# A change to a kernel

A Trainium2 kernel in Tile. Each change is traced through the code before it is run; then its result is given, and at the end why.

## The kernel

This version passes the check below. Parts that the changes do not touch are left out, as marked.

~~~python
from contextlib import ExitStack
import numpy as np
import concourse.bass as bass
import concourse.tile as tile
from concourse import mybir
from concourse._compat import with_exitstack
F32 = mybir.dt.float32
AF = mybir.ActivationFunctionType
ALU = mybir.AluOpType
AX = mybir.AxisListType
PSUM = bass.MemoryType.PSUM
C = 96
HW = 64
L = HW * HW
UPS = 2 * HW
HB = 3
DI = 2 * C
NS = 16
ND = 4
RANK = 6
T = 1024
NT = L // T
NQ = 4
QT = T // NQ
TB = 512
# ... lines 26 to 42 stand in the diff
        return t
    w1t_s = load(w1t, "w1t_s")
    b1_s = load(b1, "b1_s")
    up_s = load(up, "up_s")
    down_s = load(down, "down_s")
    ident_s = load(ident, "ident_s")
    gmask_s = load(gmask, "gmask_s")
    bumps_s = load(bumps, "bumps_s")
    convb_s = load(convb, "convb_s")
    xpt_s = load(xpt, "xpt_s")
    dtw_s = load(dtw, "dtw_s")
    fold_s = load(fold, "fold_s")
    a_s = load(alog, "a_s")
    pmat_s = load(pmat, "pmat_s")
    zwt_s = const.tile([C, DI], F32, name="zwt_s")
    nc.sync.dma_start(out=zwt_s, in_=inpt[:, DI:2 * DI])
# ... lines 59 to 62 left out
    eps_n = const.tile([128, 1], F32, name="eps_n")
    nc.gpsimd.memset(eps_n, NEPS)
    mean_s = const.tile([128, 1], F32, name="mean_s")
    nc.gpsimd.memset(mean_s, 1.0 / DI)
    w2c_s = const.tile([128, HB, C], F32, name="w2c_s")
    mt_s = const.tile([C, C], F32, name="mt_s")
    cb_s = const.tile([C, 1], F32, name="cb_s")
    wtap_s = const.tile([C, 9, DI], F32, name="wtap_s")
    pd_s = const.tile([128, 2, DI], F32, name="pd_s")
    ow_s = const.tile([128, 2, C], F32, name="ow_s")
    ob_s = const.tile([128, 2, C], F32, name="ob_s")
    with tc.tile_pool(name="setup", bufs=1) as sp, tc.tile_pool(name="setup_ps", bufs=1, space=PSUM) as spp:
# ... lines 75 to 95 left out
        for j in range(HB):
            nc.tensor.matmul(cb_ps, lhsT=w2_r[:, j, :], rhs=cv[:, j:j + 1], start=(j == 0), stop=(j == HB - 1))
        nc.vector.tensor_add(cb_s, cb_ps, b2_r)
        inx = sp.tile([C, DI], F32, name="inx")
        nc.sync.dma_start(out=inx, in_=inpt[:, 0:DI])
        cw = sp.tile([C, 9, DI], F32, name="cw")
# ... lines 102 to 104 left out
        nc.scalar.activation(a_s, a_s, AF.Exp)
        nc.vector.tensor_scalar(a_s, a_s, -1.0, None, ALU.mult)
        dsk_r = sp.tile([128, 2, ND], F32, name="dsk_r")
        nc.sync.dma_start(out=dsk_r, in_=dsk)
        dsum = sp.tile([128, 2], F32, name="dsum")
        nc.vector.tensor_reduce(dsum, dsk_r, AX.X, ALU.add)
        nc.vector.memset(dsum[0:64, 1:2], 1.0)
        on_r = sp.tile([128, 2, 2], F32, name="on_r")
        nc.sync.dma_start(out=on_r[:, :, 0], in_=onw)
        nc.sync.dma_start(out=on_r[:, :, 1], in_=onb)
        op_r = sp.tile([128, 2, C], F32, name="op_r")
        nc.sync.dma_start(out=op_r, in_=opt)
        for i in range(2):
# ... lines 118 to 140 stand in the diff
        s = small.tile([C, 8], F32, name="gs")
        for t in range(8):
            junk = piece([C, TB], "junk")
            nc.scalar.activation(junk, xt[:, TB * t:TB * t + TB], AF.Identity, accum_out=s[:, t:t + 1])
            if t % 2:
                yield
        yield
        m_ps = bank([C, 8], "m_ps")
        nc.tensor.matmul(m_ps, lhsT=gmask_s, rhs=s, start=True, stop=True)
        yield
# ... lines 151 to 157 stand in the diff
            nc.scalar.activation(
                junk, xt[:, TB * t:TB * t + TB], AF.Square, bias=nmean, accum_out=s2[:, t:t + 1]
            )
            if t % 2:
                yield
        yield
        v_ps = bank([C, 8], "v_ps")
        nc.tensor.matmul(v_ps, lhsT=gmask_s, rhs=s2, start=True, stop=True)
# ... lines 166 to 286 stand in the diff
            nc.scalar.activation(
                xgp[:, 8 * t + 1:8 * t + 9, 1:HW + 1],
# ... lines 289 to 297 stand in the diff
                    dy, dx = divmod(tap, 3)
                    nc.tensor.matmul(
# ... lines 300 to 305 stand in the diff
                nc.tensor.matmul(
# ... lines 307 to 358 stand in the diff
                for i, (w, of) in enumerate(((pmat_s[:, 0, oc], y0), (pd_s[:, 0, oc], u0), (pd_s[:, 1, oc], yu))):
# ... lines 360 to 366 stand in the diff
                        rhs=ycol[i].rearrange("c (w h) -> c h w", h=HW)[:, 8 * t:8 * t + 8, :],
                        start=False, stop=(i == 1),
# ... lines 369 to 399 stand in the diff
                nc.scalar.activation(o[:, m, :], o_ps[:, m, :], AF.Identity, scale=r[:, m:m + 1])
            e_ps = bank([128, 4, C], "oe_ps")
            for m in range(4):
                px = slice(128 * m, 128 * m + 128)
# ... lines 404 to 416 stand in the diff
            cp = es.enter_context(tc.tile_pool(name="sc_bc", bufs=5))
            p3 = es.enter_context(tc.tile_pool(name="sc_3", bufs=3))
# ... lines 419 to 441 stand in the diff
                    yield
# ... lines 443 to 456 stand in the diff
                        nc.scalar.activation(e, e, AF.Exp, scale=-1.0)
                        yield
# ... lines 459 to 464 stand in the diff
                        nc.vector.tensor_sub(s, d, s)
                        yield
                        dtu = pj.tile([128, TB], F32, name="dtu")
# ... lines 468 to 475 stand in the diff
                for what in ("dtu", "delta"):
                    t = p3.tile([128, T], F32, name=what)
                    nc.sync.dma_start(
                        out=t, in_=ctx[what][v][32 * (s0 + e):32 * (s0 + e) + 32, :].unsqueeze(1).to_broadcast(
                            [32, NQ, T]
                        )
                    )
                    got.append(t)
                return got
            def fetch_bc(ctx, r, j):
                got = []
                for what in range(2):
                    t = cp.tile([128, T], F32, name="bt" if what == 0 else "ct")
                    first = NS * what + NQ * j
                    nc.sync.dma_start(
                        out=t, in_=ctx["rows"][r, first:first + NQ, :].unsqueeze(0).to_broadcast([32, NQ, T])
                    )
                    got.append(t)
                return got
            ypart = {}
            def fetch_y0(lc, bi):
                y0 = yp.tile([128, 2 * QT], F32, name="y0")
# ... lines 498 to 503 stand in the diff
            bc = {(0, j): fetch_bc(ctxs[0], 0, j) for j in range(NQ)}
            ops = {(0, e): fetch(ctxs[0], 0, e) for e in range(2)}
            y0s, states, ys = {}, [None] * len(blocks), {}
# ... lines 507 to 513 stand in the diff
                da = aps.tile([128, T], F32, name="da")
                nc.scalar.activation(da, ops[n // NQ, e][1], AF.Exp, scale=a_s[:, k, g, units[n][2]:units[n][2] + 1])
                das[n, e] = da
            def drive(n, e):
                b = p3.tile([128, T], F32, name="b")
                nc.gpsimd.tensor_mul(b, ops[n // NQ, e][0], bc[blocks[units[n][1]][2], units[n][2]][0])
# ... lines 520 to 541 stand in the diff
                if j == 0 and pair == 1:
                    nc.tensor.matmul(
                        y.rearrange("p e t -> p (e t)"), lhsT=ident_s, rhs=y0s.pop((lc, bi)), start=True,
                        stop=False, skip_group_check=True,
                    )
                for e in range(2):
                    hc = hcs.pop((n, e))
                    for q in range(NQ):
                        nc.tensor.matmul(
                            y[32 * q:32 * q + 32, e, :], lhsT=fold_s, rhs=hc[:, QT * q:QT * q + QT],
                            start=(pair == 0 and j == 0 and e == 0), stop=(j == NQ - 1), skip_group_check=True,
# ... lines 553 to 562 stand in the diff
                    nc.sync.dma_start(out=part, in_=yt.rearrange("p e t -> p (e t)"))
                else:
                    g = s0 if v < 2 else 4
# ... lines 566 to 639 stand in the diff
                    bc[0, j] = fetch_bc(ctxs[st + 1], 0, j)
# ... lines 641 to 663 stand in the diff
    r[:lo] = 1.0
    r[n - lo + 1:] = 1.0
    r[lo] = r[n - lo] = edge
    k = np.arange(n)
    return (np.cos(2 * np.pi * (np.outer(k, k) % n) / n) @ r) / n
def _constants():
    p, j = np.arange(UPS)[:, None], np.arange(HW)[None, :]
    up = 2.0 * _low_pass(UPS, 1.0)[(p - 2 * j) % UPS]
    down = _low_pass(UPS, 0.5)[(2 * j - p) % UPS]
    c = np.arange(C)
    p128, c32 = np.arange(128), np.arange(32)
    bumps = np.zeros((128, 1))
    bumps[[2 * NS + RANK, 64 + 2 * NS + RANK]] = 1.0
    made = {
        "up": np.concatenate([up.T, up.T]),
        "down": down,
        "fold": p128[:, None] // NQ == c32[None, :],
        "ident": np.eye(128),
        "gmask": (c[:, None] // 3 == c[None, :] // 3) / (3.0 * L),
        "pmat": _blocks(np.eye(DI) - 1.0 / DI),
        "bumps": bumps,
    }
    return {k: np.ascontiguousarray(v, dtype=np.float32) for k, v in made.items()}
def _blocks(a):
    return np.stack([a[0:128], np.concatenate([a[128:], a[128:]])], axis=1)
def _layout(i):
    xpt = np.zeros((128, 2, 3, 128), np.float32)
    dtw = np.zeros((128, 2, 3, 128), np.float32)
    xw = i["L1_conv_x_proj_weight"]
    for k in range(ND):
        p, o = k // 2, 64 * (k % 2)
        rows = np.concatenate([xw[k, RANK:], xw[k, :RANK]]).T
        xpt[:, p, k % 2, o:o + 2 * NS + RANK] = rows[0:128]
        xpt[o:o + 64, p, 2, o:o + 2 * NS + RANK] = rows[128:]
        steps = np.concatenate([i["L1_conv_dt_projs_weight"][k].T, i["L1_conv_dt_projs_bias"][k][None, :]])
        at = slice(o + 2 * NS, o + 2 * NS + RANK + 1)
        dtw[at, p, k % 2, :] = steps[:, 0:128]
        dtw[at, p, 2, o:o + 64] = steps[:, 128:]
    alog = i["L1_conv_A_logs"].reshape(ND, DI // 32, 32, NQ, NQ).transpose(2, 4, 0, 1, 3)
# ... lines 703 to 709 stand in the diff
        "w2t": w2.T.reshape(HB, 128, C).swapaxes(0, 1),
        "b2": i["L0_conv_b2"].reshape(C, 1),
        "coef": i["L0_conv_coef"].reshape(HB, 128, 3).swapaxes(0, 1),
        "inpt": i["L1_conv_in_proj_w"].T,
        "convw": i["L1_conv_conv_w"].reshape(DI, 9).T,
# ... lines 715 to 717 left out
        "alog": alog.reshape(128, ND, DI // 32, NQ),
        "dsk": _blocks(i["L1_conv_Ds"].reshape(ND, DI).T),
        "onw": _blocks(i["L1_conv_out_norm_w"]),
        "onb": _blocks(i["L1_conv_out_norm_b"]),
        "opt": _blocks(i["L1_conv_out_proj_w"].T),
    }
    return {k: np.ascontiguousarray(v) for k, v in laid.items()}
def kernel(**inputs):
# ... lines 726 to 742 stand in the diff
~~~

## The check

Each version is built for the chip and then run in the instruction-level simulator with its race detector on. The run must end, and the outputs must be finite and agree with the reference within bounds. A version can fail by a data race, a semaphore race, a deadlock, NaN or inf, wrong values, a read of memory that it has not written, or a refusal by the build. The simulator fills memory that was never written with NaN and refuses most reads of bytes that still belong to an earlier tile. Tile gives a tile its slot at its first write; tiles of one tag take their slots in the order in which the code first writes them, while other ready work may be reordered; a deadlock over slots is found when the kernel is built.

## Change 1, to the kernel above

~~~diff
--- before.py
+++ after.py
@@ -26,17 +26,20 @@
 GEPS = 1e-5
 NEPS = 1e-5
 BOTH = "natural_log_exp_and_others"
-SLICES = 470
+POS = 3 * 8 * 6 * NQ
+SLICES = 490
+PSLICES = 52
 @with_exitstack
 def tile_two_blocks(
     ctx: ExitStack, tc: tile.TileContext,
     x, w1, w1t, b1, w2t, b2, coef, inpt, convw, convb, xpt, dtw, alog, dsk, onw, onb, opt,
-    up, down, fold, ident, gmask, pmat, bumps, out, xs_d, z_d, x1_d, y_d,
+    up, down, fold, ident, gmask, pmat, bumps, out,
 ):
     nc = tc.nc
-    B = x.shape[0] - 1
+    B = x.shape[0]
     const = ctx.enter_context(tc.tile_pool(name="const", bufs=1))
     dram = ctx.enter_context(tc.tile_pool(name="dram", bufs=2, space=bass.MemoryType.DRAM))
+    dimg = ctx.enter_context(tc.tile_pool(name="dimg", bufs=3, space=bass.MemoryType.DRAM))
     def load(src, name):
         t = const.tile(list(src.shape), F32, name=name)
         nc.sync.dma_start(out=t, in_=src)
@@ -118,23 +121,14 @@
             nc.vector.tensor_scalar(pd_s[:, i, :], pmat_s[:, i, :], dsum[:, i:i + 1], None, ALU.mult)
             nc.vector.tensor_scalar(ow_s[:, i, :], op_r[:, i, :], on_r[:, i, 0:1], None, ALU.mult)
             nc.vector.tensor_scalar(ob_s[:, i, :], op_r[:, i, :], on_r[:, i, 1:2], None, ALU.mult)
-        zero = sp.tile([128, L], F32, name="zero")
-        nc.vector.memset(zero, 0.0)
-        nc.sync.dma_start(out=x1_d[0], in_=zero[0:C, :])
-        for v in range(3):
-            nc.sync.dma_start(out=xs_d[0, v], in_=zero)
-        for h in range(2):
-            nc.sync.dma_start(out=z_d[0, C * h:C * h + C], in_=zero[0:C, :])
-            for r in range(2):
-                nc.sync.dma_start(out=y_d[0, r, C * h:C * h + C], in_=zero[0:C, :])
     b16 = ctx.enter_context(tc.tile_pool(name="b16", bufs=1))
-    b24 = ctx.enter_context(tc.tile_pool(name="b24", bufs=1))
+    b18 = ctx.enter_context(tc.tile_pool(name="b18", bufs=1))
     b12 = ctx.enter_context(tc.tile_pool(name="b12", bufs=1))
-    b2p = ctx.enter_context(tc.tile_pool(name="b2", bufs=9))
+    b2p = ctx.enter_context(tc.tile_pool(name="b2", bufs=11))
     small = ctx.enter_context(tc.tile_pool(name="small", bufs=2))
-    bps = ctx.enter_context(tc.tile_pool(name="b_ps", bufs=2, space=PSUM))
+    banks = []
     def bank(shape, name):
-        return bps.tile(shape, F32, name=name, tag="bank")
+        return banks[-1].tile(shape, F32, name=name, tag="bank")
     def piece(shape, name):
         return b2p.tile(shape, F32, name=name, tag="piece")
     def norm(xt):
@@ -151,7 +145,6 @@
         junk8 = small.tile([C, 8], F32, name="junk8")
         nmean = small.tile([C, 1], F32, name="nmean")
         nc.scalar.activation(junk8, m_ps, AF.Identity, scale=-1.0, accum_out=nmean)
-        yield
         s2 = small.tile([C, 8], F32, name="gs2")
         for t in range(8):
             junk = piece([C, TB], "junk")
@@ -166,121 +159,153 @@
         yield
         var = small.tile([C, 1], F32, name="var")
         nc.scalar.activation(junk8, v_ps, AF.Identity, accum_out=var)
-        yield
         rg = small.tile([C, 1], F32, name="rg")
         nc.scalar.activation(var, var, AF.Ln, bias=eps_g[0:C])
         nc.scalar.activation(rg, var, AF.Exp, scale=-0.5)
         nb = small.tile([C, 1], F32, name="nb")
+        yield
         nc.vector.tensor_mul(nb, nmean, rg)
         yield
         return rg, nb
-    def front(xi, so):
-        x_c = x[xi].rearrange("b h c w -> (b c) h w")
-        x_h = x[xi].rearrange("b h c w -> (b h) c w")
+    def front(mi):
+        x_c = x[mi].rearrange("h c w -> c h w")
+        x_h = x[mi]
+        made = image[mi] = {
+            "xs": dimg.tile([3, 128, L], F32, name="xs_d"),
+            "z": dimg.tile([DI, L], F32, name="z_d"),
+            "x1": dimg.tile([C, L], F32, name="x1_d"),
+        }
         xt = b16.tile([C, L], F32, name="xt", tag="b16")
         nc.sync.dma_start(out=xt.rearrange("c (h w) -> c h w", w=HW), in_=x_c)
         for _ in range(4):
             yield
         rg, nb = yield from norm(xt)
         s_d = dram.tile([UPS, C, HW], F32, name="s_d")
-        for half in range(2):
-            t2 = b24.tile([UPS, HW, C], F32, name="t2", tag="b24")
-            for q in range(2):
-                p0 = 64 * half + 32 * q
-                t1 = b12.tile([HW, 32, C], F32, name="t1", tag="b12")
-                for cg in range(3):
-                    xr = []
-                    for i in range(2):
-                        t = piece([128, 8, HW], "xr")
-                        for a in range(2):
-                            c0 = 48 * a + 16 * cg + 8 * i
-                            nc.sync.dma_start(out=t[64 * a:64 * a + 64], in_=x_h[:, c0:c0 + 8, :])
-                        xr.append(t)
+        def fetch_x(cg):
+            xr = []
+            for i in range(2):
+                t = piece([128, 8, HW], "xr")
+                for a in range(2):
+                    c0 = 48 * a + 16 * cg + 8 * i
+                    nc.sync.dma_start(out=t[64 * a:64 * a + 64], in_=x_h[:, c0:c0 + 8, :])
+                xr.append(t)
+            return xr
+        for p0 in range(0, UPS, 32):
+            t1 = b18.tile([HW, 32, C], F32, name="t1", tag="b18")
+            t2 = b12.tile([UPS, 32, C], F32, name="t2", tag="b12")
+            xr = fetch_x(0)
+            for _ in range(3):
+                yield
+            for cg in range(3):
+                u_ps = [bank([HW, 16, 32], "u_ps") for _ in range(2)]
+                for k in range(16):
+                    for a in range(2):
+                        on = slice(64 * a, 64 * a + 64)
+                        nc.tensor.matmul(
+                            u_ps[a][:, k, :], lhsT=xr[k // 8][on, k % 8, :], rhs=up_s[on, p0:p0 + 32],
+                            start=True, stop=True,
+                        )
+                    if k == 7:
+                        yield
+                if cg < 2:
+                    xr = fetch_x(cg + 1)
+                yield
+                for a in range(2):
+                    c0 = 48 * a + 16 * cg
+                    nc.scalar.copy(t1[:, :, c0:c0 + 16].rearrange("w p c -> w c p"), u_ps[a])
                     yield
+            def widen(g):
+                ps = bank([C, 4, UPS], "xu_ps")
+                for p in range(4):
+                    nc.tensor.matmul(
+                        ps[:, p, :], lhsT=t1[:, 4 * g + p, :], rhs=up_s[0:HW, :], start=True, stop=True
+                    )
+                return ps
+            def normed(ps):
+                xu = piece([C, 4, UPS], "xu")
+                nc.scalar.activation(xu, ps, AF.Identity, scale=rg, bias=nb)
+                return xu
+            xu_ps = widen(0)
+            yield
+            xu = normed(xu_ps)
+            yield
+            o_last = None
+            for g in range(8):
+                h_ps, hsq = [None] * HB, [None] * HB
+                for j in range(HB + 1):
+                    if j:
+                        hsq[j - 1] = piece([128, 4 * UPS], "hsq")
+                        nc.scalar.activation(hsq[j - 1], h_ps[j - 1], AF.Square, bias=b1_s[:, j - 1:j])
+                    elif o_last is not None:
+                        nc.scalar.copy(*o_last)
+                    if j < HB:
+                        h_ps[j] = bank([128, 4 * UPS], "h_ps")
+                        nc.tensor.matmul(
+                            h_ps[j], lhsT=w1t_s[:, 128 * j:128 * (j + 1)],
+                            rhs=xu.rearrange("c p q -> c (p q)"), start=True, stop=True,
+                        )
+                    elif g < 7:
+                        xu_ps = widen(g + 1)
                     yield
-                    u_ps = [bank([HW, 16, 32], "u_ps") for _ in range(2)]
-                    for k in range(16):
-                        for a in range(2):
-                            on = slice(64 * a, 64 * a + 64)
+                o_ps = bank([UPS, 4, C], "o_ps")
+                for p in range(4):
+                    if p == 2:
+                        yield
+                    nc.tensor.matmul(o_ps[:, p, :], lhsT=xu[:, p, :], rhs=mt_s, start=True, stop=False)
+                    for j in range(HB):
+                        nc.tensor.matmul(
+                            o_ps[:, p, :], lhsT=hsq[j][:, UPS * p:UPS * (p + 1)], rhs=w2c_s[:, j, :],
+                            start=False, stop=(j == HB - 1),
+                        )
+                    if p == 1 and g < 7:
+                        xu_next = normed(xu_ps)
+                row = 4 * g
+                o_last = t2[:, row:row + 4, :], o_ps
+                if g < 7:
+                    xu = xu_next
+                yield
+            nc.scalar.copy(*o_last)
+            yield
+            d_ps, sd = {}, {}
+            for cg in range(3 + 2):
+                if cg < 3:
+                    d_ps[cg] = bank([128, 8, HW], "d_ps")
+                    for k in range(8):
+                        for e in range(4):
                             nc.tensor.matmul(
-                                u_ps[a][:, k, :], lhsT=xr[k // 8][on, k % 8, :], rhs=up_s[on, p0:p0 + 32],
+                                d_ps[cg][32 * e:32 * e + 32, k, :], lhsT=t2[:, :, 32 * cg + 8 * e + k], rhs=down_s,
                                 start=True, stop=True,
                             )
-                        if k == 7:
-                            yield
-                    yield
-                    for a in range(2):
-                        c0 = 48 * a + 16 * cg
-                        nc.scalar.copy(t1[:, :, c0:c0 + 16].rearrange("w p c -> w c p"), u_ps[a])
-                        yield
-                o_last = None
-                for g in range(8):
-                    xu_ps = bank([C, 4, UPS], "xu_ps")
-                    for p in range(4):
-                        nc.tensor.matmul(
-                            xu_ps[:, p, :], lhsT=t1[:, 4 * g + p, :], rhs=up_s[0:HW, :], start=True, stop=True
-                        )
-                    yield
-                    xu = piece([C, 4, UPS], "xu")
-                    nc.scalar.activation(xu, xu_ps, AF.Identity, scale=rg, bias=nb)
-                    if o_last is not None:
-                        nc.scalar.copy(*o_last)
-                    hsq = []
-                    for j in range(HB):
-                        h_ps = bank([128, 4 * UPS], "h_ps")
-                        nc.tensor.matmul(
-                            h_ps, lhsT=w1t_s[:, 128 * j:128 * (j + 1)], rhs=xu.rearrange("c p q -> c (p q)"),
-                            start=True, stop=True,
-                        )
-                        yield
-                        hs = piece([128, 4 * UPS], "hsq")
-                        nc.scalar.activation(hs, h_ps, AF.Square, bias=b1_s[:, j:j + 1])
-                        hsq.append(hs)
-                    o_ps = bank([UPS, 4, C], "o_ps")
-                    for p in range(4):
-                        nc.tensor.matmul(o_ps[:, p, :], lhsT=xu[:, p, :], rhs=mt_s, start=True, stop=False)
-                        for j in range(HB):
-                            nc.tensor.matmul(
-                                o_ps[:, p, :], lhsT=hsq[j][:, UPS * p:UPS * (p + 1)], rhs=w2c_s[:, j, :],
-                                start=False, stop=(j == HB - 1),
-                            )
-                        if p == 1:
-                            yield
-                    o_last = (t2[:, 32 * q + 4 * g:32 * q + 4 * g + 4, :], o_ps)
-                yield
-                nc.scalar.copy(*o_last)
-            sd = None
-            for cg in range(12):
-                d_ps = bank([HW, 8, HW], "d_ps")
-                for k in range(8):
-                    nc.tensor.matmul(
-                        d_ps[:, k, :], lhsT=t2[:, :, 8 * cg + k], rhs=down_s, start=True, stop=True
-                    )
-                if sd is not None:
-                    nc.sync.dma_start(out=s_d[64 * half:64 * half + 64, 8 * cg - 8:8 * cg, :], in_=sd)
-                yield
-                sd = piece([HW, 8, HW], "sd")
-                nc.scalar.copy(sd, d_ps)
-            yield
-            nc.sync.dma_start(out=s_d[64 * half:64 * half + 64, 88:96, :], in_=sd)
-        s = b24.tile([UPS, C, HW], F32, name="s", tag="b24")
-        nc.sync.dma_start(out=s, in_=s_d)
-        x1 = b16.tile([C, L], F32, name="x1", tag="b16")
-        nc.sync.dma_start(out=x1.rearrange("c (h w) -> c h w", w=HW), in_=x_c)
-        for _ in range(10):
-            yield
+                if cg - 2 in sd:
+                    for e in range(4):
+                        c0 = 32 * (cg - 2) + 8 * e
+                        nc.sync.dma_start(out=s_d[p0:p0 + 32, c0:c0 + 8, :], in_=sd[cg - 2][32 * e:32 * e + 32])
+                if cg - 1 in d_ps:
+                    sd[cg - 1] = piece([128, 8, HW], "sd")
+                    nc.scalar.copy(sd[cg - 1], d_ps.pop(cg - 1))
+                yield
+        s = [
+            b12.tile([UPS, C, 32], F32, name="s0", tag="b12"), b18.tile([UPS, C, 32], F32, name="s1", tag="b18")
+        ]
+        for i in range(2):
+            nc.sync.dma_start(out=s[i], in_=s_d[:, :, 32 * i:32 * i + 32])
+        for _ in range(8):
+            yield
+        x1 = xt
         x1v = x1.rearrange("c (h w) -> c w h", w=HW)
-        for j0 in range(0, HW, 8):
-            e_ps = bank([C, 8, HW], "e_ps")
-            for j in range(8):
-                nc.tensor.matmul(e_ps[:, j, :], lhsT=s[:, :, j0 + j], rhs=down_s, start=True, stop=True)
-            yield
-            dst = x1v[:, j0:j0 + 8, :]
-            nc.vector.scalar_tensor_tensor(dst, e_ps, cb_s, dst, ALU.add, ALU.add)
-        yield
-        nc.sync.dma_start(out=x1_d[so].rearrange("b c l -> (b c) l"), in_=x1)
+        add = None
+        for j0 in range(0, HW + 8, 8):
+            if add is not None:
+                dst = x1v[:, j0 - 8:j0, :]
+                nc.vector.scalar_tensor_tensor(dst, add, cb_s, dst, ALU.add, ALU.add)
+            if j0 < HW:
+                add = bank([C, 8, HW], "e_ps")
+                for j in range(8):
+                    nc.tensor.matmul(add[:, j, :], lhsT=s[j0 // 32][:, :, (j0 + j) % 32], rhs=down_s, start=True, stop=True)
+            yield
+        nc.sync.dma_start(out=made["x1"], in_=x1)
         rg, nb = yield from norm(x1)
-        xgp = b24.tile([C, HW + 2, HW + 2], F32, name="xgp", tag="b24")
+        xgp = b18.tile([C, HW + 2, HW + 2], F32, name="xgp", tag="b18")
         for edge in (xgp[:, 0, :], xgp[:, HW + 1, :], xgp[:, 1:HW + 1, 0], xgp[:, 1:HW + 1, HW + 1]):
             nc.vector.memset(edge, 0.0)
         for t in range(8):
@@ -289,9 +314,17 @@
                 x1[:, TB * t:TB * t + TB].rearrange("c (h w) -> c h w", w=HW), AF.Identity, scale=rg, bias=nb,
             )
             yield
-        stores = []
         for i, n in ((0, 128), (1, 64)):
             col = b16.tile([n, L], F32, name="col", tag="b16")
+            turned = None
+            def turn(t, row, z):
+                cols = slice(TB * t, TB * t + TB)
+                nc.scalar.copy(
+                    col.rearrange("c (w h) -> c h w", h=HW)[:, 8 * t:8 * t + 8, :],
+                    row.rearrange("c (h w) -> c h w", w=HW),
+                )
+                nc.sync.dma_start(out=made["xs"][2 * i, 0:n, cols], in_=row)
+                nc.sync.dma_start(out=made["z"][128 * i:128 * i + n, cols], in_=z)
             for t in range(8):
                 c_ps = bank([n, 8, HW], "c_ps")
                 for tap in range(9):
@@ -300,6 +333,8 @@
                         c_ps, lhsT=wtap_s[:, tap, 128 * i:128 * i + n],
                         rhs=xgp[:, 8 * t + dy:8 * t + dy + 8, dx:dx + HW], start=(tap == 0), stop=(tap == 8),
                     )
+                    if tap == 2 and turned is not None:
+                        turn(*turned)
                     if tap % 3 == 2 and tap < 8:
                         yield
                 z_ps = bank([n, 8, HW], "z_ps")
@@ -307,52 +342,49 @@
                     z_ps, lhsT=zwt_s[:, 128 * i:128 * i + n], rhs=xgp[:, 8 * t + 1:8 * t + 9, 1:HW + 1],
                     start=True, stop=True,
                 )
-                for to, of in stores:
-                    nc.sync.dma_start(out=to, in_=of)
                 yield
                 row, z = piece([n, TB], "row"), piece([n, TB], "z")
                 nc.scalar.activation(
                     row, c_ps.rearrange("c h w -> c (h w)"), AF.Silu, bias=convb_s[0:n, i:i + 1]
                 )
-                nc.scalar.activation(
-                    col.rearrange("c (w h) -> c w h", h=HW)[:, :, 8 * t:8 * t + 8],
-                    c_ps.rearrange("c h w -> c w h"), AF.Silu, bias=convb_s[0:n, i:i + 1],
-                )
                 nc.scalar.activation(z, z_ps.rearrange("c h w -> c (h w)"), AF.Silu)
                 nc.scalar.preload_act_table_set(BOTH)
-                cols = slice(TB * t, TB * t + TB)
-                stores = [
-                    (xs_d[so, 2 * i, 0:n, cols].rearrange("b c l -> (b c) l"), row),
-                    (z_d[so, 128 * i:128 * i + n, cols].rearrange("b c l -> (b c) l"), z),
-                ]
-            yield
-            for to, of in stores:
-                nc.sync.dma_start(out=to, in_=of)
-            stores = []
-            to = xs_d[so, 1, :, :] if i == 0 else xs_d[so, 2, 64:128, :]
-            nc.sync.dma_start(out=to.rearrange("b c l -> (b c) l"), in_=col)
-    def finish(si, oi):
-        ycol = [b24.tile([128, L], F32, name="ycol0", tag="b24"), b16.tile([64, L], F32, name="ycol1", tag="b16")]
-        nc.sync.dma_start(out=ycol[0], in_=y_d[si, 1, 0:128, :].rearrange("b c l -> (b c) l"))
-        nc.sync.dma_start(out=ycol[1], in_=y_d[si, 1, 128:DI, :].rearrange("b c l -> (b c) l"))
+                turned = t, row, z
+                yield
+            turn(*turned)
+            yield
+            nc.sync.dma_start(out=made["xs"][1] if i == 0 else made["xs"][2, 64:128, :], in_=col)
+    def finish(mi):
+        y_d, xs_d, z_d, x1_d = (image[mi][k] for k in ("y", "xs", "z", "x1"))
+        ycol = [b18.tile([128, L], F32, name="ycol0", tag="b18"), b16.tile([64, L], F32, name="ycol1", tag="b16")]
+        nc.sync.dma_start(out=ycol[0], in_=y_d[1, 0:128, :])
+        nc.sync.dma_start(out=ycol[1], in_=y_d[1, 128:DI, :])
+        def fetch_y(t):
+            cols = slice(TB * t, TB * t + TB)
+            y0, u0, yu = piece([128, TB], "y0"), piece([128, TB], "u0"), piece([128, TB], "yu")
+            nc.sync.dma_start(out=y0, in_=y_d[0, 0:128, cols])
+            nc.sync.dma_start(out=u0, in_=xs_d[0, :, cols])
+            nc.sync.dma_start(out=yu[0:64], in_=y_d[0, 128:DI, cols])
+            nc.sync.dma_start(out=yu[64:128], in_=xs_d[2, 0:64, cols])
+            return y0, u0, yu
+        ahead = fetch_y(0)
         for _ in range(6):
             yield
-        def flat(a):
-            return a.rearrange("b c l -> (b c) l")
+        o_last = None
         for t in range(8):
             cols = slice(TB * t, TB * t + TB)
-            y0, u0, yu = piece([128, TB], "y0"), piece([128, TB], "u0"), piece([128, TB], "yu")
-            nc.sync.dma_start(out=y0, in_=flat(y_d[si, 0, 0:128, cols]))
-            nc.sync.dma_start(out=u0, in_=flat(xs_d[si, 0, :, cols]))
-            nc.sync.dma_start(out=yu[0:64], in_=flat(y_d[si, 0, 128:DI, cols]))
-            nc.sync.dma_start(out=yu[64:128], in_=flat(xs_d[si, 2, 0:64, cols]))
-            yield
-            yield
+            y0, u0, yu = ahead
             z0, z1, xt = piece([128, TB], "z0"), piece([64, TB], "z1"), piece([C, TB], "xt")
-            nc.sync.dma_start(out=z0, in_=flat(z_d[si, 0:128, cols]))
-            nc.sync.dma_start(out=z1, in_=flat(z_d[si, 128:DI, cols]))
-            nc.sync.dma_start(out=xt, in_=flat(x1_d[si, :, cols]))
-            yc = []
+            nc.sync.dma_start(out=z0, in_=z_d[0:128, cols])
+            nc.sync.dma_start(out=z1, in_=z_d[128:DI, cols])
+            nc.sync.dma_start(out=xt, in_=x1_d[:, cols])
+            yc, sq, yz = [], [], []
+            def gate(i):
+                n, z = ((128, z0), (64, z1))[i]
+                sq.append(piece([n, TB], "sq"))
+                yz.append(piece([n, TB], "yz"))
+                nc.scalar.activation(sq[i], yc[i], AF.Square)
+                nc.vector.tensor_mul(yz[i], yc[i], z)
             for ob, n in ((0, 128), (1, 64)):
                 oc = slice(128 * ob, 128 * ob + n)
                 y_ps = bank([n, 8, HW], "yc")
@@ -360,7 +392,14 @@
                     nc.tensor.matmul(
                         y_ps, lhsT=w, rhs=of.rearrange("c (h w) -> c h w", w=HW), start=(i == 0), stop=False
                     )
-                yield
+                if ob == 0 and o_last is not None:
+                    nc.vector.tensor_add(o_last[0], o_last[0], o_last[1])
+                if ob == 1:
+                    gate(0)
+                yield
+                if ob == 0 and o_last is not None:
+                    nc.sync.dma_start(out=o_last[2], in_=o_last[0])
+                    o_last = None
                 for i in range(2):
                     nc.tensor.matmul(
                         y_ps, lhsT=pmat_s[0:128 if i == 0 else 64, i, oc],
@@ -369,31 +408,25 @@
                     )
                 yc.append(y_ps.rearrange("c h w -> c (h w)"))
                 yield
-            sq0, yz0 = piece([128, TB], "sq0"), piece([128, TB], "yz0")
-            nc.scalar.activation(sq0, yc[0], AF.Square)
-            nc.vector.tensor_mul(yz0, yc[0], z0)
-            yield
-            sq1, yz1 = piece([64, TB], "sq1"), piece([64, TB], "yz1")
-            nc.scalar.activation(sq1, yc[1], AF.Square)
-            nc.vector.tensor_mul(yz1, yc[1], z1)
+            gate(1)
+            if t < 7:
+                ahead = fetch_y(t + 1)
+            yield
             v_ps = bank([128, 4], "v_ps")
+            for m in range(4):
+                px = slice(128 * m, 128 * m + 128)
+                nc.tensor.matmul(v_ps[:, m:m + 1], lhsT=sq[0][:, px], rhs=mean_s, start=True, stop=False)
+                nc.tensor.matmul(v_ps[:, m:m + 1], lhsT=sq[1][:, px], rhs=mean_s[0:64], start=False, stop=True)
             o_ps = bank([128, 4, C], "o_ps")
             for m in range(4):
                 px = slice(128 * m, 128 * m + 128)
-                nc.tensor.matmul(v_ps[:, m:m + 1], lhsT=sq0[:, px], rhs=mean_s, start=True, stop=False)
-                nc.tensor.matmul(v_ps[:, m:m + 1], lhsT=sq1[:, px], rhs=mean_s[0:64], start=False, stop=True)
-            for m in range(2):
-                px = slice(128 * m, 128 * m + 128)
-                nc.tensor.matmul(o_ps[:, m, :], lhsT=yz0[:, px], rhs=ow_s[:, 0, :], start=True, stop=False)
-                nc.tensor.matmul(o_ps[:, m, :], lhsT=yz1[:, px], rhs=ow_s[0:64, 1, :], start=False, stop=True)
-            yield
-            r = small.tile([128, 4], F32, name="r")
-            nc.scalar.activation(r, v_ps, AF.Ln, bias=eps_n)
-            nc.scalar.activation(r, r, AF.Exp, scale=-0.5)
-            for m in range(2, 4):
-                px = slice(128 * m, 128 * m + 128)
-                nc.tensor.matmul(o_ps[:, m, :], lhsT=yz0[:, px], rhs=ow_s[:, 0, :], start=True, stop=False)
-                nc.tensor.matmul(o_ps[:, m, :], lhsT=yz1[:, px], rhs=ow_s[0:64, 1, :], start=False, stop=True)
+                nc.tensor.matmul(o_ps[:, m, :], lhsT=yz[0][:, px], rhs=ow_s[:, 0, :], start=True, stop=False)
+                nc.tensor.matmul(o_ps[:, m, :], lhsT=yz[1][:, px], rhs=ow_s[0:64, 1, :], start=False, stop=True)
+                if m == 1:
+                    yield
+                    r = small.tile([128, 4], F32, name="r")
+                    nc.scalar.activation(r, v_ps, AF.Ln, bias=eps_n)
+                    nc.scalar.activation(r, r, AF.Exp, scale=-0.5)
             yield
             o = piece([128, 4, C], "o")
             for m in range(4):
@@ -404,13 +437,18 @@
                 nc.tensor.matmul(e_ps[:, m, :], lhsT=z0[:, px], rhs=ob_s[:, 0, :], start=True, stop=False)
                 nc.tensor.matmul(e_ps[:, m, :], lhsT=z1[:, px], rhs=ob_s[0:64, 1, :], start=False, stop=False)
                 nc.tensor.matmul(e_ps[:, m, :], lhsT=xt[:, px], rhs=ident_s[0:C, 0:C], start=False, stop=True)
-            yield
-            nc.vector.tensor_add(o, o, e_ps)
-            yield
-            nc.sync.dma_start(out=out[oi, cols, :].rearrange("b (m p) c -> (b p) m c", p=128), in_=o)
+                if m == 1:
+                    yield
+            o_last = o, e_ps, out[mi, cols, :].rearrange("(m p) c -> p m c", p=128)
+            yield
+        nc.vector.tensor_add(o_last[0], o_last[0], o_last[1])
+        yield
+        nc.sync.dma_start(out=o_last[2], in_=o_last[0])
     blocks = [(0, 0, 0), (0, 2, 0), (2, 0, 0), (2, 2, 1), (1, 0, 1), (1, 2, 1)]
-    steps = [(0, lc) for lc in range(NT)] + [(1, lc) for lc in range(NT - 1, -1, -1)]
-    def scan(si, background):
+    once = [(0, lc) for lc in range(NT)] + [(1, lc) for lc in range(NT - 1, -1, -1)]
+    steps = [(mi,) + st for mi in range(B) for st in once]
+    image = {}
+    def scan():
         with ExitStack() as es:
             pj = es.enter_context(tc.tile_pool(name="sc_pj", bufs=1))
             up_ = es.enter_context(tc.tile_pool(name="sc_u", bufs=3))
@@ -419,23 +457,23 @@
             p2 = es.enter_context(tc.tile_pool(name="sc_2", bufs=2))
             yp = es.enter_context(tc.tile_pool(name="sc_y", bufs=1))
             stp = es.enter_context(tc.tile_pool(name="sc_st", bufs=2))
+            banks.append(es.enter_context(tc.tile_pool(name="b_ps", bufs=2, space=PSUM)))
             aps = es.enter_context(tc.tile_pool(name="sc_aps", bufs=2, space=PSUM))
             yps = es.enter_context(tc.tile_pool(name="sc_yps", bufs=1, space=PSUM))
             gps = es.enter_context(tc.tile_pool(name="sc_gps", bufs=1, space=PSUM))
-            def project(pair, lc, out):
+            def project(mi, pair, lc, out):
                 out["rows"] = rows = dram.tile([2, 2 * NS, T], F32, name="rows")
                 out["delta"] = [dram.tile([128, T], F32, name=f"delta_d{v}") for v in range(3)]
                 out["dtu"] = [dram.tile([128, T], F32, name=f"dtu_d{v}") for v in range(3)]
+                xs_d = image[mi]["xs"]
                 for t in range(0, T, TB):
                     u = []
                     for v in range(3):
                         uv = up_.tile([128, TB], F32, name="u")
-                        nc.sync.dma_start(
-                            out=uv, in_=xs_d[si, v, :, lc * T + t:lc * T + t + TB].rearrange("b c l -> (b c) l")
-                        )
+                        nc.sync.dma_start(out=uv, in_=xs_d[v, :, lc * T + t:lc * T + t + TB])
                         u.append(uv)
-                    yield
-                    yield
+                    for _ in range(3):
+                        yield
                     pp = gps.tile([128, TB], F32, name="pp", tag="g")
                     for v in range(3):
                         nc.tensor.matmul(pp, lhsT=xpt_s[:, pair, v, :], rhs=u[v], start=(v == 0), stop=(v == 2))
@@ -443,14 +481,15 @@
                     pr = pj.tile([128, TB], F32, name="pr")
                     nc.scalar.activation(pr, pp, AF.Identity, bias=bumps_s)
                     for i, v in enumerate((0, 2, 1)):
+                        yield
                         s = gps.tile([128, TB], F32, name="s", tag="g")
                         nc.tensor.matmul(s, lhsT=dtw_s[:, pair, v, :], rhs=pr, start=True, stop=True)
-                        yield
                         if i == 0:
                             for r in range(2):
                                 nc.sync.dma_start(
                                     out=rows[r, :, t:t + TB], in_=pr[64 * r:64 * r + 2 * NS, :]
                                 )
+                        yield
                         e = pj.tile([128, TB], F32, name="e")
                         d = pj.tile([128, TB], F32, name="d")
                         nc.scalar.activation(e, s, AF.Abs)
@@ -459,6 +498,7 @@
                         nc.scalar.activation(d, e, AF.Ln, bias=one_s)
                         yield
                         nc.vector.scalar_tensor_tensor(d, s, 0.0, d, ALU.max, ALU.add)
+                        yield
                         nc.scalar.activation(s, e, AF.Identity, bias=one_s)
                         yield
                         nc.vector.scalar_tensor_tensor(s, s, -1.0, e, ALU.add, ALU.subtract)
@@ -468,8 +508,10 @@
                         delta = pj.tile([128, TB], F32, name="delta")
                         nc.vector.tensor_mul(dtu, s, u[v])
                         nc.scalar.copy(delta, s)
+                        if i < 2:
+                            yield
+                        nc.sync.dma_start(out=out["dtu"][v][:, t:t + TB], in_=dtu)
                         nc.sync.dma_start(out=out["delta"][v][:, t:t + TB], in_=delta)
-                        nc.sync.dma_start(out=out["dtu"][v][:, t:t + TB], in_=dtu)
             def fetch(ctx, bi, e):
                 v, s0, r = blocks[bi]
                 got = []
@@ -498,6 +540,8 @@
                 nc.sync.dma_start(out=y0, in_=ypart[lc, bi])
                 return y0
             units = [(si_, bi, j) for si_ in range(len(steps)) for bi in range(len(blocks)) for j in range(NQ)]
+            per_step = len(blocks) * NQ
+            per_image = len(once) * per_step
             ctxs = [{} for _ in steps]
             for _ in project(*steps[0], ctxs[0]):
                 pass
@@ -507,7 +551,7 @@
             def group(n, e):
                 st, bi, _ = units[n]
                 v, s0, r = blocks[bi]
-                return 2 * steps[st][0] + r, s0 + e if v < 2 else 4 + e
+                return 2 * steps[st][1] + r, s0 + e if v < 2 else 4 + e
             das, bs, hcs = {}, {}, {}
             def decay(n, e):
                 k, g = group(n, e)
@@ -520,22 +564,21 @@
                 bs[n, e] = b
             def recur(n, e, out):
                 st, bi, j = units[n]
-                pair, lc = steps[st]
-                first = st % NT == 0
+                pair = steps[st][1]
                 da, b = das.pop((n, e)), bs.pop((n, e))
-                before = 0.0 if first else states[bi][0][:, e, j:j + 1]
+                before = 0.0 if st % NT == 0 else states[bi][0][:, e, j:j + 1]
                 if pair == 0:
                     nc.vector.tensor_tensor_scan(out, da, b, before, ALU.mult, ALU.add)
                 else:
                     nc.vector.tensor_tensor_scan(out[:, ::-1], da[:, ::-1], b[:, ::-1], before, ALU.mult, ALU.add)
-            def keep(n, e, h):
+            def keep(n, e, h, copy):
                 st, bi, j = units[n]
                 if st % NT < NT - 1:
-                    end = h[:, T - 1:T] if steps[st][0] == 0 else h[:, 0:1]
-                    nc.scalar.copy(states[bi][1][:, e, j:j + 1], end)
+                    end = h[:, T - 1:T] if steps[st][1] == 0 else h[:, 0:1]
+                    copy(states[bi][1][:, e, j:j + 1], end)
             def read_out(n):
                 st, bi, j = units[n]
-                pair, lc = steps[st]
+                _, pair, lc = steps[st]
                 if j == 0:
                     ys[n // NQ] = yps.tile([128, 2, QT], F32, name="y")
                 y = ys[n // NQ]
@@ -553,10 +596,11 @@
                         )
             def store(n):
                 st, bi, _ = units[n]
-                pair, lc = steps[st]
+                mi, pair, lc = steps[st]
                 v, s0, r = blocks[bi]
                 yt = yp.tile([128, 2, QT], F32, name="yt")
                 nc.scalar.copy(yt, ys.pop(n // NQ))
+                yield
                 if pair == 0:
                     part = dram.tile([128, 2 * QT], F32, name="part", tag=f"part{lc}_{bi}")
                     ypart[lc, bi] = part
@@ -566,74 +610,96 @@
                     for q in range(NQ):
                         first = T * lc + QT * q
                         nc.sync.dma_start(
-                            out=y_d[si, r, 32 * g:32 * g + 64, first:first + QT].rearrange(
-                                "b (e c) t -> (b c) e t", e=2
+                            out=image[mi]["y"][r, 32 * g:32 * g + 64, first:first + QT].rearrange(
+                                "(e c) t -> c e t", e=2
                             ),
                             in_=yt[32 * q:32 * q + 32, :, :],
                         )
+            class Background:
+                def __init__(self, gen, slices, positions):
+                    self.gen, self.slices, self.positions, self.at, self.n = gen, slices, positions, 0, 0
+                def slot(self):
+                    self.at += 1
+                    if self.gen is not None and self.n * self.positions < self.at * self.slices:
+                        self.n += 1
+                        if next(self.gen, 0) == 0:
+                            self.gen = None
+                def drain(self):
+                    while self.gen is not None:
+                        self.n += 1
+                        if next(self.gen, 0) == 0:
+                            self.gen = None
+            nothing = Background(None, 0, 1)
+            ahead_gen = behind_gen = step_gen = nothing
+            def slot():
+                step_gen.slot()
+                (ahead_gen if ahead_gen.gen is not None else behind_gen).slot()
             for e in range(2):
                 drive(0, e)
                 decay(0, e)
-            gen, bg_n = None, 0
             last = len(units) - 1
-            def slot(k):
-                nonlocal gen, bg_n
-                if gen is not None and next(gen, 0) == 0:
-                    gen = None
-                while bg_n < SLICES * (2 * k + 1) // (2 * len(units) - 8):
-                    bg_n += 1
-                    if next(background, 0) == 0:
-                        break
+            storing = None
             for n, (st, bi, j) in enumerate(units):
-                pair, lc = steps[st]
+                mi, pair, lc = steps[st]
                 v, s0, r = blocks[bi]
                 m = n // NQ
+                if n % per_image == 0:
+                    image[mi]["y"] = dram.tile([2, DI, L], F32, name="y_d")
+                    behind_gen.drain()
+                    ahead_gen = behind_gen = nothing
+                    if mi + 1 < B:
+                        ahead_gen = Background(front(mi + 1), SLICES, POS)
+                    if mi > 0:
+                        behind_gen = Background(finish(mi - 1), SLICES, POS)
                 if j == 0:
                     if bi == 0 and st + 1 < len(steps):
-                        gen = project(*steps[st + 1], ctxs[st + 1])
+                        if steps[st + 1][0] > mi:
+                            ahead_gen.drain()
+                        step_gen = Background(project(*steps[st + 1], ctxs[st + 1]), PSLICES, 60)
                     new = stp.tile([128, 2, NQ], F32, name="new", tag=f"st{bi}")
                     states[bi] = (states[bi][1] if states[bi] else None, new)
                 if j == 1:
+                    ahead = None
                     if bi + 1 < len(blocks):
                         ahead = ctxs[st], bi + 1
                     elif n + NQ <= last:
-                        if gen is not None:
-                            for _ in gen:
-                                pass
-                            gen = None
+                        step_gen.drain()
                         ahead = ctxs[st + 1], 0
-                    else:
-                        ahead = None
                     if ahead:
                         ops[m + 1, 0] = fetch(*ahead, 0)
-                    if n + NQ <= last and steps[units[n + NQ - 1][0]][0] == 1:
+                    if n + NQ <= last and steps[units[n + NQ - 1][0]][1] == 1:
                         st2, bi2, _ = units[n + NQ - 1]
-                        y0s[steps[st2][1], bi2] = fetch_y0(steps[st2][1], bi2)
+                        y0s[steps[st2][2], bi2] = fetch_y0(steps[st2][2], bi2)
                 if n < last:
                     drive(n + 1, 0)
                 h = das[n, 0]
                 recur(n, 0, h)
                 if n < last:
                     drive(n + 1, 1)
-                keep(n, 0, h)
                 hc = p2.tile([128, T], F32, name="hc")
                 nc.vector.tensor_mul(hc, h, bc[r, j][1])
                 hcs[n, 0] = hc
+                keep(n, 0, h, nc.scalar.copy)
                 if n < last:
                     decay(n + 1, 0)
                 if n:
                     read_out(n - 1)
-                slot(2 * n)
-                if n and units[n - 1][2] == NQ - 1:
-                    store(n - 1)
+                slot()
                 h = p2.tile([128, T], F32, name="h")
                 recur(n, 1, h)
-                keep(n, 1, h)
+                keep(n, 1, h, nc.vector.tensor_copy)
                 if n < last:
                     decay(n + 1, 1)
+                if n and units[n - 1][2] == NQ - 1:
+                    storing = store(n - 1)
+                    next(storing)
+                slot()
                 nc.gpsimd.tensor_mul(h, h, bc[r, j][1])
                 hcs[n, 1] = h
-                slot(2 * n + 1)
+                slot()
+                if storing is not None:
+                    next(storing, 0)
+                    storing = None
                 if bi == 2:
                     bc[1, j] = fetch_bc(ctxs[st], 1, j)
                 elif bi == len(blocks) - 1 and st + 1 < len(steps):
@@ -641,23 +707,22 @@
                 if j == 2 and ahead:
                     ops[m + 1, 1] = fetch(*ahead, 1)
             read_out(last)
-            store(last)
-            for _ in background:
+            for _ in store(last):
                 pass
-    def both(*gens):
-        for g in gens:
-            yield from g
-    def at(i):
-        return bass.ds(i, 1)
+            behind_gen.drain()
+            banks.pop()
     with tc.manual_schedule():
-        for _ in front(at(0), at(1)):
-            pass
-    with tc.For_i(0, B, 1) as i:
-        with tc.manual_schedule():
-            scan(at(i + 1), both(finish(at(i), at(i)), front(at(i + 1), at(i + 2))))
-    with tc.manual_schedule():
-        for _ in finish(at(B), at(B)):
-            pass
+        with tc.tile_pool(name="first_ps", bufs=8, space=PSUM) as pool:
+            banks.append(pool)
+            for _ in front(0):
+                pass
+            banks.pop()
+        scan()
+        with tc.tile_pool(name="last_ps", bufs=8, space=PSUM) as pool:
+            banks.append(pool)
+            for _ in finish(B - 1):
+                pass
+            banks.pop()
 def _low_pass(n, edge):
     r = np.zeros(n)
     lo = n // 4
@@ -703,7 +768,7 @@
     w1, w2 = i["L0_conv_W1"], i["L0_conv_W2"]
     x = i["x"].transpose(0, 1, 3, 2)
     laid = {
-        "x": np.concatenate([x, x[0:1]]),
+        "x": x,
         "w1": w1.reshape(HB, 128, C).swapaxes(0, 1),
         "w1t": w1.T,
         "b1": i["L0_conv_b1"].reshape(HB, 128).T,
@@ -726,17 +791,15 @@
     import concourse.bacc as bacc
     from concourse.bass_utils import run_bass_kernel_spmd
     arrays = {**_layout({k: np.asarray(v) for k, v in inputs.items()}), **_constants()}
-    B = arrays["x"].shape[0] - 1
+    B = arrays["x"].shape[0]
     nc = bacc.Bacc("TRN2", target_bir_lowering=False, num_devices=1)
     args = {
         k: nc.dram_tensor(f"in_{k}", a.shape, mybir.dt.from_np(a.dtype), kind="ExternalInput").ap()
         for k, a in arrays.items()
     }
-    args["out"] = nc.dram_tensor("out_0", (B + 1, L, C), F32, kind="ExternalOutput").ap()
-    for name, shape in (("xs_d", (3, 128, L)), ("z_d", (DI, L)), ("x1_d", (C, L)), ("y_d", (2, DI, L))):
-        args[name] = nc.dram_tensor(name, (B + 2,) + shape, F32, kind="Internal").ap()
+    args["out"] = nc.dram_tensor("out_0", (B, L, C), F32, kind="ExternalOutput").ap()
     with tile.TileContext(nc) as tc:
         tile_two_blocks(tc, **args)
     r = run_bass_kernel_spmd(nc, [{f"in_{k}": a for k, a in arrays.items()}], core_ids=[0])
     y = r.results[0]["out_0"]
-    return np.ascontiguousarray(y[1:].reshape(B, HW, HW, C))
+    return np.ascontiguousarray(y.reshape(B, HW, HW, C))
~~~

### Trace

1. The diff in order.
 - Constants: POS = 3*8*6*4 = 576, SLICES 490, PSLICES 52. The DRAM arguments become tiles from `dimg` (bufs=3) and `dram` (bufs=2).
 - The zero stores go. `b24` becomes `b18`, `b2` gets 11 slots, and PSUM banks come from `banks[-1]`.
 - `norm`: yields move.
 - `front`: four 32-row passes, `t1` in `b18`, `t2` in `b12`, `s` split in two, `x1 = xt`, and `col` filled by a copy from `row`.
 - `finish`: prefetch by `fetch_y`, a delayed output add, and `gate`.
 - `scan`: one unrolled loop over all images, `Background` objects, three slots per unit, `store` as a generator, and `keep` with a copy argument.
 - The tail replaces `For_i` with `front(0)`, `scan()`, `finish(B - 1)`. The host side drops the padding images.

2. PSUM space. In `scan`, `b_ps` is 2 banks, `aps` is 2 slots of 1024 fp32 = 4 banks, and `yps` and `gps` take 1 each: 8. `first_ps` and `last_ps` have 8 one-bank slots and are open only outside `scan`. This fits 8 banks.

3. SBUF. `b24` fell from 64*96*4 = 24576 bytes to `xgp`'s 66*66*4 = 17424, while two pieces add 4096. The total shrinks by about 3,000 bytes, so no space question remains.

4. Can two banks carry the `g` loop? `widen(0)` takes A and `normed` reads it. h0 takes B, h1 takes A, h2 takes B after hsq0 has read it, `widen(1)` takes A after hsq1, `o_ps` takes B after hsq2, and `normed` reads A at p=1. At g=1, j=0 the copy of `o_last` reads B, h0 takes A and h1 takes B. Each reuse has its reader earlier in the code. At g=7 no `widen` is issued and the copy after the loop empties `o_ps`.

5. The down pass: cg=0 writes d0; cg=1 writes d1 and copies d0; cg=2 writes d2 into d0's bank, stores sd[0] and copies d1; cg=3 stores sd[1] and copies d2; cg=4 stores sd[2]. The four `e` outputs sit on separate quadrants of one bank and none accumulates, so `start=True` clears nothing that is needed. Channel 32*cg+8*e+k matches `c0 = 32 * (cg - 2) + 8 * e`.

6. Is `x1 = xt` still the raw image? `norm(xt)` only reads xt, so yes. The loop to `HW + 8` reaches j0=64, adds columns 56 to 63 and issues no matmul. `col` takes the `b16` slot only after `xgp` and the x1 store have read x1.
 - `turn` writes `col` viewed as c h w at rows 8t to 8t+7 from `row` viewed likewise; the shapes are [n, 8, 64] on both sides.

7. `finish` pieces: z0, z1, xt, sq, yz, sq, yz, three prefetched, o: 11 per trip, in 11 slots. Each slot's former tile has its last reader earlier, o included, since its store comes after the first yield of the next trip. Banks: y A, y B, v A, o B, e A, next y B; `e_ps` is added before the next ob=1 group takes A. That closes.

8. `keep(n, 1, h, nc.vector.tensor_copy)` reads SBUF h ahead of the GpSimd multiply that overwrites it in place, and Tile tracks that overwrite. GpSimd touches no PSUM there.

9. Image buffers. `front(mi+1)`, scan mi and `finish(mi-1)` use three images at once, and y_d of mi and of mi-1 are both in use; `behind_gen.drain()` ends finish(mi-2) before y of mi is first written.

10. Is y of image mi-1 complete when `finish(mi-1)` begins? At `n % per_image == 0` the code makes `behind_gen = Background(finish(mi - 1), SLICES, POS)`. The last unit of image mi-1 is n-1, with j=3, bi=5, pair 1, lc=0. Its result is still in PSUM: `store(n - 1)` is made in iteration n, and its DMA to `image[mi]["y"]` is issued only by the second `next(storing, 0)`, after the third `slot()`.
 - The first `slot()` of that iteration stands right after `read_out(n - 1)`, ahead of both.

11. For a middle image, `ahead_gen.gen` is a live `front(mi+1)`, so that slot goes to `front` and `finish` starts many units later. There the store precedes it.

12. For mi = B-1, `if mi + 1 < B` is false, so `ahead_gen` is `nothing`, whose gen is None. `(ahead_gen if ahead_gen.gen is not None else behind_gen).slot()` picks `behind_gen`. There at=1 and n=0, and 0*576 < 1*490 holds, so `next(self.gen, 0)` runs `finish(B-2)` at once.
 - Its first lines issue `nc.sync.dma_start(out=ycol[0], in_=y_d[1, 0:128, :])`, all 4096 columns.

13. Which bytes are missing? Block 5 is (1, 2, 1): v=1, s0=2, r=1, g=2. The pending store covers y[1, 64:128, 0:1024] in four 256-column pieces. No other unit writes them: block 4 gives rows 0 to 63, block 3 rows 128 to 191, and the other lc other columns. So `ycol[0]` loads 64 rows by 1024 columns that nothing has written in this tile.

14. Does dependency tracking save it? Tile orders accesses as the code lists them. The load is listed before the store, so the store is made to wait for the load, never the reverse. No race arises; the load reads too early on every schedule.
 - These bytes of the tile are unwritten DRAM when B is at least 2. B is not printed. With B = 1 no `finish` runs in `scan`, but the replaced `For_i` over images makes a batch likely.

15. Other names: `group`, `recur`, `fetch_y0` and `project` use the shifted indices of the three-part steps consistently. `ahead_gen.drain()` precedes the next image's projection, so `xs` is ready there. Part tiles are rewritten in pair 0 before pair 1 reads them.

16. Weighing: the one fault found is the load of `ycol[0]` in the first slot of the last image, certain for B of at least 2. It should show first as a read of bytes never written or belonging to an earlier tile; NaN from the fill, or stale finite values, would be the later forms of the same fault. The forecast is a refused read.

Verdict before the run: it reads memory that it has not written, or goes out of bounds (chance of passing: 8 in 100).

### Result

The version produced NaN or inf.

~~~text
NonfiniteError: y_d_141648 has 65536 nan elements, 12.5%
~~~

## Trying a fix

Steps 10 to 14 found this: the 65536 nan elements are the 64 rows by 1024 columns of step 13, and 12.5% is their share of `ycol[0]`'s 128 by 4096 load. `finish(mi - 1)` must become available only after the last pending store's DMAs are listed.

~~~diff
--- before.py
+++ after.py
@@ -650,6 +650,4 @@
                     if mi + 1 < B:
                         ahead_gen = Background(front(mi + 1), SLICES, POS)
-                    if mi > 0:
-                        behind_gen = Background(finish(mi - 1), SLICES, POS)
                 if j == 0:
                     if bi == 0 and st + 1 < len(steps):
@@ -701,4 +699,6 @@
                     next(storing, 0)
                     storing = None
+                if n % per_image == 0 and mi > 0:
+                    behind_gen = Background(finish(mi - 1), SLICES, POS)
                 if bi == 2:
                     bc[1, j] = fetch_bc(ctxs[st], 1, j)
~~~

At an image boundary `behind_gen` stays `nothing` through three slots. `finish(mi - 1)` is then created after the last `next(storing, 0)`, so its loads follow every write of that y tile. It starts three of 576 slots later in the last image, and the existing drains still end it. No buffer is added. The remaining risk is a second fault in the last image or the tail that the NaN stopped from showing. Chance of passing: 88 in 100.

The patched version passed the check.

The pass confirms that creating `finish(mi - 1)` after the final `next(storing, 0)` removes the NaN, and no second fault showed; the patched version was not run on a chip. The patch cures the fault by listing the store first. It gives up the first three slots of `behind_gen` in the last image and keeps the rest of the change.

## Why change 1 failed

The deciding rule is Tile's: it orders accesses as the code issues them, so a load issued before the store cannot wait for it. That unwritten memory is NaN is the check's rule.

In the kernel before the change, `store(last)` ran inside each `scan`, before the next loop trip's `finish`. By the failing version's order a chip would be harmed too: it would load whatever bytes the buffer held (not run).

The trace in hindsight. The cause was right; the form was not. Steps 10, 12 and 13 decided it: the pending store, the `nothing` fallback with 0*576 < 1*490, and the missing rows and columns.

Step 16 misses in "The forecast is a refused read" and in placing NaN among "the later forms": the run reported NaN and no refusal.

Step 14 left B open, as it is not printed. NaN fill means that these bytes were still unwritten.

To carry over. When a store is split into a deferred generator and background work is started at a loop boundary, list the first background slot against the last deferred write of the previous trip, especially on the last trip, where the work that normally takes that slot is absent.
